# A change to a kernel

A Trainium2 kernel in raw Bass. Each change is traced through the code before it is run; then its result is given, and at the end why.

## The inputs

The reference program's inputs, by name, type and shape:

~~~text
x: float32 [4, 256, 256]
ctx_2048: float32 [4, 256, 256]
pos_BxS2: int32 [4, 256]
itok_BxS_4096_4607: int32 [4, 256]
L0_attn_wq: float32 [256, 256]
L0_attn_wk: float32 [256, 256]
L0_attn_wv: float32 [256, 256]
L0_attn_wo: float32 [256, 256]
L0_attn_fq1_w: float32 [16, 16]
L0_attn_fq1_b: float32 [16]
L0_attn_fq2_w: float32 [16, 16]
L0_attn_fq2_b: float32 [16]
L0_attn_fk1_w: float32 [16, 16]
L0_attn_fk1_b: float32 [16]
L0_attn_fk2_w: float32 [16, 16]
L0_attn_fk2_b: float32 [16]
L0_attn_norm_w: float32 [16]
L0_xattn_Wq: float32 [2048, 256]
L0_xattn_Wk: float32 [512, 256]
L0_xattn_Wv: float32 [512, 256]
L0_xattn_Wo: float32 [256, 2048]
L0_xattn_q_norm_w: float32 [128]
L0_xattn_k_norm_w: float32 [128]
L0_ffn_w_fc: float32 [640, 256]
L0_ffn_w_proj: float32 [256, 640]
L1_attn_in_proj_weight: float32 [1024, 256]
L1_attn_conv1d_weight: float32 [512, 4]
L1_attn_x_proj_weight: float32 [160, 512]
L1_attn_dt_proj_weight: float32 [512, 128]
L1_attn_dt_proj_bias: float32 [512]
L1_attn_A_log: float32 [512, 16]
L1_attn_D: float32 [512]
L1_attn_out_proj_weight: float32 [256, 512]
L1_xattn_Wq: float32 [256, 256]
L1_xattn_Wk: float32 [256, 256]
L1_xattn_Wv: float32 [256, 256]
L1_ffn_W_gate: float32 [16, 256]
L1_ffn_W_qkv: float32 [768, 256]
L2_attn_w_qkv: float32 [768, 256]
L2_attn_b_qkv: float32 [768]
L2_attn_w_out: float32 [256, 256]
L2_attn_b_out: float32 [256]
L2_xattn_Wq: float32 [256, 256]
L2_xattn_bq: float32 [256]
L2_xattn_Wkv: float32 [256, 512]
L2_xattn_bkv: float32 [512]
L2_xattn_Wp: float32 [256, 256]
L2_xattn_bp: float32 [256]
L2_ffn_router_w: float32 [8, 256]
L2_ffn_wg: float32 [8, 256, 256]
L2_ffn_wu: float32 [8, 256, 256]
L2_ffn_wd: float32 [8, 256, 256]
L3_attn_W_rvk: float32 [768, 256]
L3_attn_W_out: float32 [256, 256]
L3_attn_time_decay: float32 [256]
L3_attn_time_first: float32 [256]
L3_xattn_Wi: float32 [768, 16]
L3_xattn_bi: float32 [16]
L3_xattn_Wf: float32 [768, 16]
L3_xattn_bf: float32 [16]
L3_xattn_ln_scale: float32 [256]
L3_ffn_w_gate_up: float32 [2048, 256]
L3_ffn_w_down: float32 [256, 1024]
~~~

## The kernel

This version passes the check below. Parts that the changes do not touch are left out, as marked.

~~~python
from contextlib import ExitStack, contextmanager
import itertools
import numpy as np
import concourse.bass as bass
from concourse import mybir
P = 128
B, S, D = 4, 256, 256
TOK = B * S
NT = TOK // P
F32 = mybir.dt.float32
BF16 = mybir.dt.bfloat16
I32 = mybir.dt.int32
# ... lines 13 to 16 left out
AX = mybir.AxisListType
# ... lines 18 to 35 left out
def few(w, parts=P):
# ... lines 37 to 39 left out
def pack_weights(a):
# ... lines 41 to 61 left out
    L["L1_xattn"] = dict(wq=T("L1_xattn_Wq"), wk=channel_rows(np.ascontiguousarray(kv[:, 0].T)),
                         wv=channel_rows(np.ascontiguousarray(kv[:, 1].T)))
# ... lines 64 to 76 left out
    apart = np.zeros((16, 1), a["L3_xattn_bi"].dtype)
    L["L3_xattn"] = dict(wif=channel_rows(np.concatenate([a["L3_xattn_Wi"], np.zeros_like(a["L3_xattn_Wi"]),
                                                          a["L3_xattn_Wf"]], 1)),
                         bif=few(np.concatenate([a["L3_xattn_bi"].reshape(16, 1), apart,
# ... lines 81 to 84 left out
def shape_constants():
    p, j = np.arange(P)[:, None], np.arange(P)[None, :]
    f = np.float32
    inv_freq = (f(1.0) / np.power(f(10000.0), np.arange(0, P, 2, dtype=f) / f(P))).astype(f)
    return dict(
        ident=(p == j).astype(f),
        keep=(p <= j).astype(f),
        deny_q=np.where(j > p, f(NEG), f(0)),
# ... lines 93 to 98 stand in the diff
    at, n = {}, 0
    for k, v in parts.items():
        at[k] = (n, v.shape[1])
        n += v.shape[1]
    return np.ascontiguousarray(np.concatenate(list(parts.values()), 1).astype(np.float32, copy=False)), at
class Count:
# ... lines 105 to 112 left out
def places(g, ctx):
    def sb(name, shape, dtype=F32):
        g.count += 1
        return ctx.enter_context(g.nc.sbuf_tensor(f"{name}_{g.count}", shape, dtype))
    def pb(name, shape, dtype=F32):
        g.count += 1
        return ctx.enter_context(g.nc.psum_tensor(f"{name}_{g.count}", shape, dtype))
    return sb, pb
# ... lines 121 to 130 left out
def bcast(ap, n):
    return ap.unsqueeze(len(ap.shape)).to_broadcast([*ap.shape, n])
def mid(ap, n):
    return ap.unsqueeze(1).to_broadcast([ap.shape[0], n, *ap.shape[1:]])
# ... lines 135 to 138 left out
        sb, pb = places(g, ctx)
        ps = [pb(f"{name}_ps{i}", [P, 512]) for i in range(NB)]
# ... lines 141 to 223 left out
    Y, X, XT = g.Y, g.X, g.XT
    with ExitStack() as ctx:
        sb, pb = places(g, ctx)
# ... lines 227 to 229 left out
        ps = [pb(f"ln_ps{i}", [P, 4, P]) for i in range(4)]
# ... lines 231 to 295 left out
        sb, pb = places(g, ctx)
# ... lines 297 to 324 left out
def out_residual(g, src, w, kt, bias=None, scale=None):
    nc = g.nc
    with ExitStack() as ctx:
        sb, pb = places(g, ctx)
        ps = [pb(f"res_ps{i}", [P, 256]) for i in range(4)]
        with stage(g, "res_product res_summed res_biased res_stats") as (block, product, summed, biased, stats_made):
            @block.tensor
            def _(pe):
                for i in range(NT):
                    if i >= 4:
                        pe.wait_ge(summed, i - 3)
# ... lines 336 to 354 left out
def L0_attn(g, W):
    nc = g.nc
    with ExitStack() as ctx:
        sb, pb = places(g, ctx)
        q1, kT = sb("q1", [P, 2, TOK]), sb("kT", [P, 2, TOK])
# ... lines 360 to 362 left out
        with ExitStack() as ctx2:
# ... lines 364 to 372 left out
            for w, src, dst, bc in ((W("fq1"), q0, q1, 0), (W("fk1"), k0, k1, 2)):
                for m in range(2):
                    for n in range(2):
                        part = slice(n * 512, n * 512 + 512)
# ... lines 377 to 385 left out
def feature_products(g, W, q0, q1, k0, k1, kT, fb):
    nc = g.nc
    with ExitStack() as ctx:
        sb, pb = places(g, ctx)
        ps = [pb(f"fp_ps{i}", [P, 512]) for i in range(4)]
        with stage(g, "fp_product fp_multiplied") as (block, product, multiplied):
# ... lines 392 to 400 left out
            def _(dve):
                for i in range(8):
                    dve.wait_ge(product, i + 1)
                    a, dst, bc = ((q1, q1, 1), (k1, kT, 3))[i // 4]
                    m, part = i % 4 // 2, slice(i % 2 * 512, i % 2 * 512 + 512)
# ... lines 406 to 410 left out
def gqa(g, W, cos, sin):
# ... lines 412 to 415 left out
    N, U = 16 * B, 16 * B
    SCALE = 128 ** -0.5
    with ExitStack() as ctx:
        sb, pb = places(g, ctx)
        pj, pi = pb("gq_item", [P, 512]), pb("gq_item_t", [P, 4, P])
        sc = [pb(f"gq_s{i}", [P, 512]) for i in range(2)]
        pt = [pb(f"gq_t{i}", [P, 2, 256]) for i in range(2)]
        po, py = pb("gq_o", [P, 256]), pb("gq_y", [P, 2, 256])
# ... lines 424 to 453 left out
        with stage(g, "gq_proj gq_copied gq_weighted gq_sine gq_cosine gq_squared gq_reduced gq_rotated gq_mean "
# ... lines 455 to 484 left out
            def scores(c):
                b, u = c // 16, c % 16
                nc.tensor.wait_ge(item_stored, 12 * b + 6 + 2 * (u // 4))
                for t in range(2):
                    if c >= 1:
                        nc.tensor.wait_ge(exped, 2 * (c - 1) + t + 1)
                    nc.tensor.matmul(sc[t][:, :], QT[:, u, t * P:t * P + P], KT[b % 2][:, u // 4, :],
                                     start=True, stop=True).then_inc(scored, 1)
# ... lines 493 to 503 left out
            def outputs(c):
                b, u = c // 16, c % 16
                nc.tensor.wait_ge(evac_v, c + 1)
                nc.tensor.wait_ge(evac_a, c + 1)
                if c >= 1:
                    nc.tensor.wait_ge(stored, c)
                for k in range(4):
                    last = nc.tensor.matmul(po[:, :], V[b % 2][:, k, u // 4 * P:u // 4 * P + P], prT[c % 2][:, k, :],
                                            start=(k == 0), stop=(k == 3))
                last.then_inc(out_ready, 1)
# ... lines 514 to 592 left out
            def _(act):
                for s in range(U + LAG + 4):
# ... lines 595 to 602 left out
                    if 0 <= c < U:
# ... lines 604 to 607 left out
                        for t in range(2):
                            nc.scalar.activation(pr[c % 2][:, t, :], sc[t][:, :], ACT.Exp, bias=bias[:, c, t:t + 1],
                                                 scale=rq[b % 2][:, t, u:u + 1],
                                                 accum_out=sm[:, c, t:t + 1]).then_inc(exped, 1)
# ... lines 612 to 709 left out
        self.g, self.items, self.groups, self.coef, self.arrived = g, items, groups, coef, arrived
        sb, _ = places(g, ctx)
        n = max(groups) + 1
        self.count, self.ngroups = len(items), n
        self.part = sb("ta_part", [P, len(items)])
# ... lines 715 to 750 left out
        w, _, out = self.items[i]
# ... lines 752 to 761 left out
        sb, pb = places(g, ctx)
        tf = g.ternary.tf.rearrange("p (a b) -> p a b", a=2)
        tp = g.ternary.tp.rearrange("p (a b) -> p a b", a=5)
        sc, sall = g.ternary.scales, sb("ff_all", [P, 1])
        h = sb("ff_h", [P, 5, TOK])
        r = [sb(f"ff_r{i}", [P, 512]) for i in range(3)]
        ps = [pb(f"ff_ps{i}", [P, 512]) for i in range(3)]
        py = [pb(f"ff_y{i}", [P, 512]) for i in range(3)]
# ... lines 770 to 824 left out
        sb, pb = places(g, ctx)
# ... lines 826 to 832 left out
def selective_scan(g, W, delta, dx, xc, rows, bct, zs):
    nc = g.nc
    CT, NS, HT = 4, 16, 512
    U = 2 * NS * CT
    LAG = 4
    with ExitStack() as ctx:
        sb, pb = places(g, ctx)
# ... lines 840 to 947 left out
    G = B * 8
    wq, wk, wv = W("wq", 2), W("wk", 2), W("wv", 2)
    with ExitStack() as ctx:
        sb, pb = places(g, ctx)
        sc = [pb(f"bc_s{i}", [P, 512]) for i in range(4)]
        po = [pb(f"bc_o{i}", [P, S]) for i in range(2)]
# ... lines 954 to 959 left out
        kT, qT = ([sb(f"bc_{n}{i}", [P, 2, 16, P], BF16) for i in range(2)] for n in ("kT", "qT"))
# ... lines 961 to 1037 left out
            def out_turns(i):
                nc.tensor.wait_ge(out_stored, i + 1)
                if i >= 1:
                    nc.tensor.wait_ge(normed, i)
                for t in range(2):
                    last = nc.tensor.transpose(pt[:, t].rearrange("p h d -> p (h d)"), ob[i % 2][:, t * P:t * P + P],
                                               g.ident)
                last.then_inc(out_turned, 1)
# ... lines 1046 to 1130 left out
                def store_out(i):
                    dve.wait_ge(used, i + 1)
                    if i >= 2:
                        dve.wait_ge(out_turned, i - 1)
                    nc.vector.tensor_copy(ob[i % 2][:, :], po[i % 2][:, :]).then_inc(out_stored, 1)
# ... lines 1136 to 1186 left out
    U = B * 16
    wqkv, wg = W("wqkv", 2), W("wg", 2)
    with ExitStack() as ctx:
        sb, pb = places(g, ctx)
        sc = [pb(f"sh_s{i}", [P, 512]) for i in range(3)]
        ptb = [pb(f"sh_t{i}", [P, 512]) for i in range(2)]
        pt = [t[:, 0:384].rearrange("p (a b) -> p a b", a=3) for t in ptb]
        po = [pb(f"sh_o{i}", [P, S]) for i in range(2)]
        pot = pb("sh_ot", [P, 2, 4, 32])
        plg = pot[:].rearrange("p t h d -> p (t h d)")[:, 0:128].rearrange("p (t h) -> p t h", t=NT)
        qT, kT = sb("sh_q", [P, NT, 16, P], BF16), sb("sh_k", [P, NT, P], BF16)
# ... lines 1198 to 1235 left out
            def turn_keys(b):
                nc.tensor.wait_ge(kterms, b + 1)
                if b >= 2:
                    nc.tensor.wait_ge(kstored, b - 1)
                for t in range(2):
                    last = nc.tensor.transpose(po[b % 2][:, 64 * t:64 * t + 64].bitcast(BF16),
                                               kst[:, 2 * b + t].rearrange("p j d -> p (j d)"), g.ident_b)
                last.then_inc(kturned, 1)
# ... lines 1244 to 1281 left out
            def out_turns(i):
                nc.tensor.wait_ge(out_stored, i + 1)
                if i >= 1:
                    nc.tensor.wait_ge(normed, i)
                for t in range(2):
                    last = nc.tensor.transpose(pot[:, t].rearrange("p h d -> p (h d)"), ob[i % 2][:, t * P:t * P + P],
                                               g.ident)
                last.then_inc(out_turned, 1)
# ... lines 1290 to 1333 left out
                def store_keys(b):
                    act.wait_ge(kturned, b + 1)
                    nc.scalar.copy(kT[:, 2 * b:2 * b + 2, :].rearrange("p t n -> p (t n)"),
                                   po[b % 2][:, 0:P].bitcast(BF16)).then_inc(kstored, 1)
# ... lines 1338 to 1431 left out
                def store_out(i):
                    dve.wait_ge(used, i + 1)
                    if i >= 2:
                        dve.wait_ge(out_turned, i - 1)
                    nc.vector.tensor_copy(ob[i % 2][:, :], po[i % 2][:, :]).then_inc(out_stored, 1)
# ... lines 1437 to 1482 left out
        sb, pb = places(g, ctx)
        pj, sc, py = ([pb(f"si_{n}{i}", [P, 512]) for i in range(2)] for n in ("j", "s", "y"))
        pt, po = pb("si_t", [P, 2, S]), pb("si_o", [P, 2, S])
        qT, kT, oT = ([sb(f"si_{n}{i}", [P, 2, S]) for i in range(2)] for n in ("qT", "kT", "oT"))
# ... lines 1487 to 1510 left out
            def scores(b):
                nc.tensor.wait_ge(queries, 2 * b + 2)
                nc.tensor.wait_ge(keys, 2 * b + 2)
                if b >= 2:
                    nc.tensor.wait_ge(exped, 2 * b - 2)
                for t in range(2):
                    for k in range(2):
                        last = nc.tensor.matmul(sc[b % 2][:, t * S:t * S + S], qT[b % 2][:, k, t * P:t * P + P],
                                                kT[b % 2][:, k, :], start=(k == 0), stop=(k == 1))
                last.then_inc(scored, 1)
# ... lines 1521 to 1528 left out
            def outputs(b):
                nc.tensor.wait_ge(copied, b + 1)
                nc.tensor.wait_ge(values, b + 1)
                if b >= 1:
                    nc.tensor.wait_ge(stored, 2 * b)
                for c in range(2):
                    for k in range(2):
                        last = nc.tensor.matmul(po[:, c, :], v[b % 3][:, k, c * P:c * P + P], prT[b % 2][:, k, :],
                                                start=(k == 0), stop=(k == 1))
                last.then_inc(out_ready, 1)
# ... lines 1539 to 1621 left out
                def finish(b):
                    for t in range(2 * b, 2 * b + 2):
                        fin.add(t)
                    for t in range(2 * b, 2 * b + 2):
                        fin.observe(t)
# ... lines 1627 to 1646 left out
        sb, pb = places(g, ctx)
        qT, kT = sb("qT", [P, NT, 8, P], BF16), sb("kT", [P, NT, 8, P], BF16)
# ... lines 1649 to 1655 left out
    U = NT * 16
# ... lines 1657 to 1661 left out
        sb, pb = places(g, ctx)
        sc = [pb(f"qc_s{i}", [P, TOK]) for i in range(3)]
        po = [pb(f"qc_o{i}", [P, 256]) for i in range(2)]
# ... lines 1665 to 1692 left out
            def scores(u):
                t, h = u // 16, u % 16
                e = slice(64 * (h % 2), 64 * (h % 2) + 64)
                if u >= 3:
                    nc.tensor.wait_ge(exped, u - 2)
                for n in range(2):
                    last = nc.tensor.matmul(sc[u % 3][:, n * 512:n * 512 + 512], qT[e, t, h // 2, :],
                                            kT[e, 4 * n:4 * n + 4, h // 2, :], start=True, stop=True)
                last.then_inc(scored, 1)
            def outputs(u):
                t, h = u // 16, u % 16
                nc.tensor.wait_ge(turned[u % R], 16 * (u // R + 1))
                if h == 0 and t >= 2:
                    nc.tensor.wait_ge(normed, t - 1)
                for k in range(NT):
                    last = nc.tensor.matmul(po[t % 2][:, 16 * h:16 * h + 16], prT[u % R][:, k, :].bitcast(F16),
                                            vi[:, h // 8, k, 16 * (h % 8):16 * (h % 8) + 16], start=(k == 0), stop=(k == NT - 1))
                last.then_inc(used, 1)
# ... lines 1711 to 1803 left out
    sb, _ = places(g, ctx)
# ... lines 1805 to 1815 left out
    wgu, wd, sc, router = g.wgu, g.wd, g.ahead.scales, W("router", 2)
    with ExitStack() as ctx:
        sb, pb = places(g, ctx)
# ... lines 1819 to 1828 left out
        pgu, pt, py, px = ([pb(f"x_{n}{i}", [P, 512]) for i in range(2)] for n in ("pgu", "pt", "py", "px"))
# ... lines 1830 to 1927 left out
                def keep(i):
                    n, e = spreads[i]
                    act.wait_ge(spread, i + 1)
                    nc.scalar.copy(mb[:, e, n * 512:n * 512 + 512], buffer(i)[:, :]).then_inc(kept_act, 1)
# ... lines 1932 to 1996 left out
                def keep(i):
                    n, e = spreads[i]
                    dve.wait_ge(spread, i + 1)
                    nc.vector.tensor_copy(mb[:, e, n * 512:n * 512 + 512], buffer(i)[:, :]).then_inc(kept_dve, 1)
# ... lines 2001 to 2066 left out
def L3_attn(g, W, weights):
    nc = g.nc
    rvk, wout, td, tf = W("rvk", 2), W("wout", 2), W("td"), W("tf")
    HT = 512
    units = [(hf, m) for hf in range(2) for m in range(2)]
    with ExitStack() as ctx:
        sb, pb = places(g, ctx)
        kp = [pb(f"dm_k{i}", [P, HT]) for i in range(2)]
        vp = [pb(f"dm_vr{i}", [P, HT]) for i in range(4)]
        ps = [pb(f"dm_out{i}", [P, 256]) for i in range(2)]
# ... lines 2077 to 2082 left out
        before = lambda x, u: x[:, u, :, 0:S]
# ... lines 2084 to 2246 left out
def L3_xattn(g, W, weights):
    nc = g.nc
    U, G = B * 16, B * 4
    wif, bias, ln = W("wif", 6), W("bif"), W("ln")
    ahead = g.ahead
    with ExitStack() as ctx:
        sb, pb = places(g, ctx)
        sc = [pb(f"mc_s{i}", [P, 512]) for i in range(3)]
        pm = [pb(f"mc_m{i}", [P, 512]) for i in range(2)]
        po = [pb(f"mc_o{i}", [P, S]) for i in range(2)]
        pot = pb("mc_ot", [P, 2, 4, 32])
# ... lines 2258 to 2260 left out
        qm = [g.gap[:, 0:4096].rearrange("p (j c s) -> p j c s", j=8, c=2), sb("mc_qm", [P, 8, 2, S])]
# ... lines 2262 to 2266 left out
        parts = sb("mc_parts", [P, TOK], BF16)
# ... lines 2268 to 2271 left out
        with stage(g, "mc_ctx_in mc_gates mc_gstored mc_softplus mc_F mc_a mc_M mc_fm mc_parts mc_chain mc_turned mc_at mc_floor "
# ... lines 2273 to 2317 left out
            def scores(u):
# ... lines 2319 to 2323 left out
                c, t0 = hd // 8, b * S
# ... lines 2325 to 2334 left out
            def outputs(i):
# ... lines 2336 to 2350 left out
            def out_turns(i):
                nc.tensor.wait_ge(out_stored, i + 1)
                if i >= 1:
                    nc.tensor.wait_ge(done, i)
                for t in range(2):
                    last = nc.tensor.transpose(pot[:, t].rearrange("p h d -> p (h d)"), ob[i % 2][:, t * P:t * P + P],
                                               g.ident)
                last.then_inc(out_turned, 1)
# ... lines 2359 to 2395 left out
            def _(act):
# ... lines 2397 to 2402 left out
                def sum_weights(first, last):
                    for i in range(first, last):
                        if i >= 1:
                            act.wait_ge(ahead_sum, i)
                        nc.scalar.activation(ahead.low[0][:], ahead.items[i][0], ACT.Abs,
                                             accum_out=ahead.part[:, i:i + 1]).then_inc(ahead_sum, 1)
# ... lines 2409 to 2422 left out
                def store_out(i):
                    act.wait_ge(used, i + 1)
                    if i >= 2:
                        act.wait_ge(out_turned, i - 1)
                    nc.scalar.copy(ob[i % 2][:, :], po[i % 2][:, :]).then_inc(out_stored, 1)
# ... lines 2428 to 2465 left out
            def _(dve):
# ... lines 2467 to 2548 left out
                for u in range(U + 6):
                    if u < U:
# ... lines 2551 to 2553 left out
                        nc.vector.tensor_tensor(w[u % 8], sc[u % 3][:, 0:384].rearrange("p (a b) -> p a b", a=3),
                                                E[u % 3][:, :].rearrange("p (a b) -> p a b", a=3),
                                                ALU.mult).then_inc(weighted, 1)
# ... lines 2557 to 2580 left out
    sb, _ = places(g, ctx)
# ... lines 2582 to 2584 left out
    for group, (w, dst) in enumerate(((W("gu"), flat(g.wgu)), (W("dn"), flat(g.wdn)))):
# ... lines 2586 to 2590 left out
def L3_ffn(g, W, weights, result):
    nc = g.nc
    FF = 1024
    with ExitStack() as ctx:
        sb, pb = places(g, ctx)
        wgu, wdn, sc = g.wgu, g.wdn, g.ahead.scales
# ... lines 2597 to 2607 left out
        py = [pb(f"f3_y{i}", [P, 256]) for i in range(2)]
        with stage(g, "f3_cin f3_x_scaled f3_x_made f3_x_turned f3_x_stored f3_product f3_silu f3_h f3_chain f3_rounded f3_q "
# ... lines 2610 to 2614 left out
            def _(pe):
# ... lines 2616 to 2643 left out
                def down(t):
                    pe.wait_ge(hT_ready, t + 1)
                    if t >= 2:
                        pe.wait_ge(fin.summed, t - 1)
# ... lines 2648 to 2692 left out
            def _(dve):
# ... lines 2694 to 2707 left out
                def add(t):
                    dve.wait_ge(y_ready, t + 1)
                    nc.vector.scalar_tensor_tensor(g.Y[:, t, :], py[t % 2][:, :], out[:, t:t + 1], g.X[:, t, :],
                                                   ALU.mult, ALU.add).then_inc(fin.summed, 1)
# ... lines 2712 to 2749 left out
class RopeAhead:
# ... lines 2751 to 2757 left out
        sb, _ = places(g, ctx)
# ... lines 2759 to 2765 left out
    def scratch(self, ctx):
        sb, _ = places(self.g, ctx)
        self.pf = sb("rope_pf", [P, 16])
        self.f, self.n = (sb(f"rope_{x}", [P, 16, 64]) for x in "fn")
    def find_angles(self, link, angles):
# ... lines 2771 to 2774 left out
        link(nc.vector.tensor_tensor(f[:], bcast(pf[:, :], 64), mid(self.g.inv_freq, 16), ALU.mult))
# ... lines 2776 to 2790 left out
        nc.vector.tensor_scalar(c[:], c[:], -1.0, np.pi / 2, ALU.mult, ALU.add).then_inc(angles, 1)
    def take_sines(self, angles, sines):
        nc = self.g.nc
        nc.scalar.wait_ge(angles, 1)
        nc.scalar.activation(self.cos[:], self.cos[:], ACT.Sin).then_inc(sines, 1)
        nc.scalar.activation(self.sin[:], self.sin[:], ACT.Sin).then_inc(sines, 1)
class LanesAhead:
    CHUNKS = 8
    def __init__(self, g, ctx, n):
# ... lines 2800 to 2810 stand in the diff
            if k >= 2:
                nc.sync.wait_ge(summed, k)
            nc.sync.dma_start(self.w[k % 2][:, 1:1 + n], self.g.a["lanes"][:, k * n:k * n + n]).then_inc(arrived[k % 2], 16)
    def sum_chunk(self, k, arrived, summed):
        nc = self.g.nc
        if k == 0:
            nc.vector.memset(self.w[0][:, 0:1], 0.0).then_inc(summed, 1)
        nc.vector.wait_ge(arrived[k % 2], 16 * (k // 2 + 1))
        nc.vector.wait_ge(summed, k + 1)
        to = self.part[:, :] if k == self.CHUNKS - 1 else self.w[(k + 1) % 2][:, 0:1]
        nc.vector.tensor_reduce(to, self.w[k % 2][:, :], AX.X, ALU.add, apply_absolute_value=True).then_inc(summed, 1)
    def turn(self, summed, turned):
        nc = self.g.nc
        nc.tensor.wait_ge(summed, self.CHUNKS + 1)
        nc.tensor.transpose(self.ps[0:1, 0:32], self.part[:, :], self.g.ident[0:32, 0:32]).then_inc(turned, 1)
    def add_lanes(self, turned, chain, total):
        nc, row = self.g.nc, self.row
        link = Count(nc.vector, chain)
        nc.vector.wait_ge(turned, 1)
        link(nc.vector.tensor_copy(row[:].rearrange("p a b -> p (a b)"), self.ps[0:1, 0:32]))
        for m in (8, 4, 2):
            link(nc.vector.tensor_tensor(row[:, :, 0:m], row[:, :, 0:m], row[:, :, m:2 * m], ALU.add))
        nc.vector.tensor_tensor(row[:, :, 0:1], row[:, :, 0:1], row[:, :, 1:2], ALU.add).then_inc(total, 1)
    def spread(self, total, turned):
        nc = self.g.nc
        nc.tensor.wait_ge(total, 1)
        nc.tensor.matmul(self.ps[:, 32:34], self.g.ones[0:1, :], self.row[:, :, 0], start=True, stop=True).then_inc(turned, 1)
    def keep(self, turned, total):
        nc = self.g.nc
        nc.vector.wait_ge(turned, 2)
        nc.vector.tensor_copy(self.sums[:, :], self.ps[:, 32:34]).then_inc(total, 1)
        nc.vector.wait_ge(total, 2)
class FirstTernary:
    PIECES = 4
    def __init__(self, g, W, ctx, gap, arrived):
        self.g, self.arrived = g, arrived
        sb, _ = places(g, ctx)
# ... lines 2848 to 2853 left out
    def piece(self, k):
        half = slice(k % 2 * 640, k % 2 * 640 + 640)
# ... lines 2856 to 2861 left out
    def compare(self, k, limits, made, lower):
        nc = self.g.nc
        i, w, _ = self.piece(k)
        if k == 0:
            nc.gpsimd.wait_ge(limits, 2)
            nc.gpsimd.wait_ge(self.g.weights_in, self.arrived)
# ... lines 2868 to 2880 left out
        sb, _ = places(g, ctx)
# ... lines 2882 to 2893 left out
def turned_out(g, y, w):
    nc = g.nc
    with ExitStack() as ctx:
        sb, pb = places(g, ctx)
        ps = [pb(f"to_ps{i}", [P, 256]) for i in range(2)]
        pt = [pb(f"to_pt{i}", [P, 4, P]) for i in range(2)]
        yt = [sb(f"to_yt{i}", [P, 4, P]) for i in range(2)]
        with stage(g, "to_turned to_stored to_product to_summed to_stats") as (
                block, turned, stored, product, summed, stats_made):
            @block.tensor
            def _(pe):
                for i in range(NT + 1):
# ... lines 2906 to 2911 left out
                    if i >= 1:
                        t = i - 1
                        pe.wait_ge(stored, t + 1)
                        if t >= 2:
                            pe.wait_ge(summed, t - 1)
# ... lines 2917 to 2928 left out
            def _(dve):
                for t in range(NT + 1):
                    if t < NT:
                        dve.wait_ge(product, t + 1)
                        nc.vector.scalar_tensor_tensor(g.Y[:, t, :], ps[t % 2][:, :], 1.0, g.X[:, t, :], ALU.mult,
                                                       ALU.add).then_inc(summed, 1)
                    if t >= 1:
                        dve.wait_ge(summed, t)
                        tile_stats(g, t - 1).then_inc(stats_made, 1)
                dve.wait_ge(stats_made, NT)
def scan_inputs(g, W, xc, zs, delta, dx, bct, rows):
    nc = g.nc
    win, xp, dtw, cw, dtb = W("win", 2), W("xp", 4), W("dt"), W("cw", 4), W("dtb")
    CT, HT = 4, 512
    with ExitStack() as ctx:
        sb, pb = places(g, ctx)
# ... lines 2945 to 2948 left out
        part = lambda hf: slice(hf * HT, hf * HT + HT)
        batches = lambda t, hf, m: t[:, m, part(hf)].rearrange("p (b t) -> p b t", b=2)
        FEW = 2 + CT + CT
        with stage(g, "si_xproduct si_tap si_conv si_silu si_zproduct si_zstored si_mproduct si_mstored si_dx") as (
# ... lines 2953 to 3009 left out
            def _(act):
# ... lines 3011 to 3014 left out
                def silu(hf, m):
                    i = CT * hf + m
                    act.wait_ge(conv, 3 * i + 3)
                    nc.scalar.activation(xc[:, m, part(hf)], xc[:, m, part(hf)], ACT.Silu).then_inc(silud, 1)
# ... lines 3019 to 3021 left out
                def arrived(j):
                    act.wait_ge(mproduct, j + 1)
                    return mps[j % 3]
                def store_rank(hf):
                    nc.scalar.copy(low[:, part(hf)], arrived(FEW * hf)[:, :]).then_inc(mstored, 1)
                    nc.scalar.copy(bc[:, part(hf)], arrived(FEW * hf + 1)[0:32, :]).then_inc(mstored, 1)
                def store_steps(hf):
                    for t in range(CT):
                        nc.scalar.copy(bct[:, CT * hf + t, :], arrived(FEW * hf + 2 + t)[:, 0:32]).then_inc(mstored, 1)
# ... lines 3031 to 3080 left out
class Finish:
    NAMES = "fi_product fi_summed fi_stats fi_var fi_std fi_chain fi_x fi_turned fi_stored"
    def __init__(self, g, ctx, sems, ps, pt, before=None, scale=1.0):
        self.g, self.ps, self.pt, self.scale = g, ps, pt, scale
        self.before = g.X if before is None else before
        (self.product, self.summed, self.stats, self.var, self.std, self.chain, self.x, self.turned, self.stored) = sems
        sb, _ = places(g, ctx)
# ... lines 3088 to 3128 left out
    def turn(self, half):
        nc, g = self.g.nc, self.g
        nc.tensor.wait_ge(self.x, 4 * half + 4)
        for c in range(2):
            if half == 1:
                nc.tensor.wait_ge(self.stored, c + 1)
            for j in range(4):
                last = nc.tensor.transpose(self.pt[c][:, j * P:j * P + P], g.X[:, 4 * half + j, c * P:c * P + P], g.ident)
            last.then_inc(self.turned, 1)
# ... lines 3138 to 3142 left out
def quantized_inputs(g, W, qT, kT, vi, sq, wp, ahead):
# ... lines 3144 to 3148 left out
    with ExitStack() as ctx:
        sb, pb = places(g, ctx)
# ... lines 3151 to 3161 left out
        with stage(g, "qi_bias qi_product qi_stored qi_turned qi_rounded qi_zeroed qi_kscaled qi_first qi_rest qi_second "
# ... lines 3163 to 3170 left out
            def _(pe):
# ... lines 3172 to 3180 left out
                def turn(i):
                    src, p = (kc, i) if i < PAIRS else (qc, i - PAIRS)
                    pe.wait_ge(stored, 4 * (i // PAIRS) + 2 * (p // 2) + 2)
                    if i >= 3:
                        pe.wait_ge(rounded, i - 2)
                    for t in range(2):
                        for m in range(2):
                            at = (2 * p + t) * P
                            last = nc.tensor.transpose(tps[i % 3][:, t, m * P:m * P + P], src[:, m, at:at + P], g.ident)
                    last.then_inc(turned, 1)
# ... lines 3191 to 3204 left out
            def _(act):
# ... lines 3206 to 3220 left out
                def sum_weights(first, last):
                    for i in range(first, last):
                        if i >= 1:
                            act.wait_ge(ahead_sum, i)
                        nc.scalar.activation(ahead.low[0][:], ahead.items[i][0], ACT.Abs,
                                             accum_out=ahead.part[:, i:i + 1]).then_inc(ahead_sum, 1)
# ... lines 3227 to 3242 left out
                act.wait_ge(g.weights_in, ahead.arrived)
# ... lines 3244 to 3254 left out
            def _(pool):
# ... lines 3256 to 3271 left out
                nc.gpsimd.tensor_tensor(g.X[:], g.X[:], mid(bp, NT), ALU.add).then_inc(x_biased, 1)
# ... lines 3273 to 3282 left out
            def _(dve):
# ... lines 3284 to 3329 left out
                dve.wait_ge(g.weights_in, ahead.arrived)
                nc.vector.tensor_reduce(ahead.part[:, SPLIT:], ahead.rest, AX.X, ALU.add,
                                        apply_absolute_value=True).then_inc(ahead_reduced, 1)
                ahead.thresholds(pa, ahead_total, link)
            @block.sync
            def _(sp):
                def turn_keys(p):
                    sp.wait_ge(k_made, p + 1)
                    for t in range(2):
                        sp.dma_start(kT[:, 2 * p + t], ks[p][:, 16 * t:16 * t + 16].rearrange("p h j d -> p (h j d)"),
                                     transpose=True).then_inc(landed[p], 16)
# ... lines 3341 to 3346 left out
                for p in range(PAIRS):
                    turn_keys(p)
                for p in range(PAIRS):
                    turn_queries(p)
                for m in range(2):
                    sp.wait_ge(v_made, m + 1)
                    sp.dma_start(vi[:, m], vb[:, m, :], transpose=True).then_inc(v_out, 16)
                for p in range(PAIRS):
                    sp.wait_ge(landed[p], 64)
# ... lines 3356 to 3379 stand in the diff
            @block.gpsimd
# ... lines 3381 to 3389 stand in the diff
                            nc.gpsimd.memset(x[:, :, :, 16:32], 0.0).then_inc(blank, 1)
            def turn_keys(b):
                if b >= 1:
                    nc.tensor.wait_ge(stated, 2 * b)
                for c in range(2):
                    last = nc.tensor.transpose(pst[:, c, :], kT[:, c, b * S:b * S + P], g.ident)
                last.then_inc(keys_turned, 1)
# ... lines 3397 to 3434 stand in the diff
                if i >= 1:
                    nc.tensor.wait_ge(done, i)
                for t in range(2):
                    last = nc.tensor.transpose(pot[:, t].rearrange("p h d -> p (h d)"), ob[i % 2][:, t * P:t * P + P],
                                               g.ident)
                last.then_inc(out_turned, 1)
# ... lines 3441 to 3463 stand in the diff
                    act.wait_ge(keys_turned, b + 1)
                    if b >= 1:
                        act.wait_ge(summed, b)
                    nc.scalar.copy(kd[:], pst[:, 0:2, :]).then_inc(keys_stored, 1)
                def store_out(i):
                    act.wait_ge(used, i + 1)
                    if i >= 2:
# ... lines 3471 to 3515 stand in the diff
    with ExitStack() as ctx:
        sb, pb = places(g, ctx)
        g.X, g.Y, g.XT, g.CT = sb("X", [P, NT, D]), sb("Y", [P, NT, D]), sb("XT", [P, 2, TOK]), sb("CT", [P, 2, TOK])
        g.stats = sb("stats", [P, NT, 6])
        g.consts = sb("consts", [P, sum(n for _, n in const_at.values())])
        width = max(spans[i][1] + spans[i + 1][1] for i in range(len(spans) - 1))
        region = sb("weights", [P, width])
        g.wbuf = [region[:, 0:n] if i % 2 == 0 else region[:, width - n:width] for i, (_, n) in enumerate(spans)]
        const = lambda n: g.consts[:, const_at[n][0]:const_at[n][0] + const_at[n][1]]
        g.ident = const("ident")
        g.keep = const("keep")
        g.deny_q = const("deny_q")
# ... lines 3528 to 3533 stand in the diff
        keep3 = sb("keep3", [P, 3, P])
        g.keep3 = keep3[:, :, :]
        ident_b = sb("ident_b", [P, P], BF16)
        g.ident_b = ident_b[:, :]
        deny_b, deny_kb, third_b = sb("deny_b", [P, P], BF16), sb("deny_kb", [P, P], BF16), sb("third_b", [P, 32], BF16)
# ... lines 3539 to 3546 left out
        def weights_of(i):
            def W(name, k=None):
                n0, n = parts[i][name]
# ... lines 3550 to 3555 left out
        g.lanes = LanesAhead(g, ahead, 640 * D // 16)
# ... lines 3557 to 3560 left out
        with stage(g, "keep_made") as (block, keep_made):
            @block.vector
            def _(dve):
                nc.vector.tensor_copy(keep3[:, 0, :], g.keep).then_inc(keep_made, 1)
                nc.vector.tensor_copy(keep3[:, 1, :], g.ones).then_inc(keep_made, 1)
                nc.vector.tensor_copy(keep3[:, 2, :], g.keep).then_inc(keep_made, 1)
# ... lines 3567 to 3575 left out
        for i in range(first, last + 1):
# ... lines 3577 to 3582 left out
            arrived = 16 * got if i < last else None
# ... lines 3584 to 3603 left out
def layouts(inputs):
    a = {k: np.asarray(v) for k, v in inputs.items()}
    packed = pack_weights(a)
    blocks, spans, parts, n0 = [], [], [], 0
# ... lines 3608 to 3617 left out
    arrays = dict(x=tm(a["x"]), xT=cm(a["x"]), ctx=tm(a["ctx_2048"]), ctxT=cm(a["ctx_2048"]),
                  pos=pt(a["pos_BxS2"]), itok=pt(a["itok_BxS_4096_4607"]), consts=consts,
                  lanes=np.ascontiguousarray(np.concatenate(
# ... lines 3621 to 3623 left out
def kernel(**inputs):
    import concourse.bacc as bacc
    from concourse.bass_utils import run_bass_kernel_spmd
    arrays, parts, spans, const_at = layouts(inputs)
# ... lines 3628 to 3635 left out
~~~

## The check

Each version is built for the chip and then run in the instruction-level simulator with its race detector on. The run must end, and the outputs must be finite and agree with the reference within bounds. A version can fail by a data race, a semaphore race, a deadlock, NaN or inf, wrong values, a read of memory that it has not written, or a refusal by the build. The simulator fills memory that was never written with NaN and refuses most reads of bytes that still belong to an earlier tile.

## Change 1, to the kernel above

~~~diff
--- before.py
+++ after.py
@@ -93,6 +93,8 @@
         deny_k=np.where(p > j, f(-NEG), f(0)),
         third=((p % 32 == np.arange(32)[None, :]) & (p < 96)).astype(f),
         eighth=(p // 16 == np.arange(8)[None, :]).astype(f),
+        paired=(p // 16 == np.array([0, 2, 4, 6, 1, 3, 5, 7])[None, :]).astype(f),
+        parity=(p // 16 % 2 == np.arange(2)[None, :]).astype(f),
         inv_freq=rows(inv_freq), ones=np.ones((P, P), f),
         rank=rows(np.arange(16, 0, -1).astype(f)))
 def pack(parts):
@@ -2800,11 +2802,11 @@
         self.g, self.n = g, n // self.CHUNKS
         sb, _ = places(g, ctx)
         self.sums = sb("lane_sums", [P, 2])
-    def scratch(self, ctx):
-        sb, pb = places(self.g, ctx)
+    def scratch(self, ctx, ps):
+        sb, _ = places(self.g, ctx)
         self.w = [sb(f"lane_w{i}", [32, 1 + self.n]) for i in range(2)]
         self.part, self.row = sb("lane_part", [32, 1]), sb("lane_row", [1, 2, 16])
-        self.ps = pb("lane_ps", [P, 64])
+        self.ps = ps
     def fetch(self, arrived, summed):
         nc, n = self.g.nc, self.n
         for k in range(self.CHUNKS):
@@ -3356,24 +3358,26 @@
                 sp.wait_ge(v_out, 32)
 def chunked_core(g, q, kT, v, o, lanes):
     nc = g.nc
-    U = B * 16
-    G = U // 4
+    G = B * 4
     with ExitStack() as ctx:
         sb, pb = places(g, ctx)
-        sc = [pb(f"cc_s{i}", [P, 2, P]) for i in range(3)]
+        sc = pb("cc_s", [P, 4, 4, P])
         po = [pb(f"cc_o{i}", [P, S]) for i in range(2)]
         pot, pst = pb("cc_ot", [P, 2, 4, 32]), pb("cc_st", [P, 4, P])
-        qm = [sb(f"cc_qm{i}", [P, 8, 2, S]) for i in range(2)]
-        w = [sb(f"cc_w{i}", [P, 2, P]) for i in range(8)]
+        qm = [sb(f"cc_qm{i}", [P, 2, 2, S]) for i in range(2)]
+        w = [sb(f"cc_w{i}", [P, 4, 2, P]) for i in range(2)]
         ob = [sb(f"cc_ob{i}", [P, S]) for i in range(2)]
         kd = sb("cc_kd", [P, 2, P])
         state = [sb(f"cc_state{i}", [P, 2, 8, 32]) for i in range(2)]
-        lanes.scratch(ctx)
+        lanes.scratch(ctx, pst[:, 0, 0:64])
+        lane_chunk = {i: k for k, i in enumerate((1, 3, 5, 7, 9, 11, 13, 14))}
         with stage(g, "cc_zeroed cc_blank cc_q_masked cc_keys_turned cc_keys_stored cc_summed cc_state cc_scored cc_weighted "
                       "cc_used cc_out_stored cc_out_turned cc_done cc_lane_even cc_lane_odd cc_lane_summed cc_lane_turned "
                       "cc_lane_chain cc_lane_total") as (
                 block, zeroed, blank, q_masked, keys_turned, keys_stored, summed, stated, scored, weighted,
                 used, out_stored, out_turned, done, lane_even, lane_odd, lane_summed, lane_turned, lane_chain, lane_total):
+            def group(i):
+                return i // 4, i % 4 // 2, i % 2
             @block.sync
             def _(sp):
                 lanes.fetch((lane_even, lane_odd), lane_summed)
@@ -3381,9 +3385,9 @@
             def _(pool):
                 for b in range(B):
                     if b >= 2:
-                        pool.wait_ge(scored, 16 * (b - 1))
-                    for j in range(8):
-                        nc.gpsimd.tensor_scalar(qm[b % 2][:, j], q[:, :, b * S:b * S + S], g.eighth[:, j:j + 1], 0.25,
+                        pool.wait_ge(scored, 4 * (b - 1))
+                    for r in range(2):
+                        nc.gpsimd.tensor_scalar(qm[b % 2][:, r], q[:, :, b * S:b * S + S], g.parity[:, r:r + 1], 0.25,
                                                 ALU.mult, ALU.mult).then_inc(q_masked, 1)
                     if b == 0:
                         for x in state:
@@ -3397,38 +3401,40 @@
             def sum_keys(b):
                 nc.tensor.wait_ge(keys_stored, b + 1)
                 for c in range(2):
-                    last = nc.tensor.matmul(pst[:, 2 + c, :], kd[:, c, :], v[:, 2 * b, 8 * c:8 * c + 8, :], start=True, stop=True)
+                    for r in range(2):
+                        last = nc.tensor.matmul(pst[:, 2 + c, 64 * r:64 * r + 64], kd[:, c, :], v[:, 2 * b, 8 * c + r:8 * c + 8:2, :],
+                                                start=True, stop=True)
                 last.then_inc(summed, 1)
-            def scores(u):
-                b, h = u // 16, u % 16
-                if u >= 3:
-                    nc.tensor.wait_ge(weighted, u - 2)
-                if h < 8:
-                    nc.tensor.wait_ge(q_masked, 8 * b + h + 1)
-                c = h // 8
+            def scores(i):
+                b, c, r = group(i)
+                nc.tensor.wait_ge(q_masked, 2 * b + r + 1)
+                if i >= 1:
+                    nc.tensor.wait_ge(weighted, i)
                 for t in range(2):
                     t0 = b * S + t * P
-                    last = nc.tensor.matmul(sc[u % 3][:, t, :], kT[:, c, t0:t0 + P], qm[b % 2][:, h % 8, c, t * P:t * P + P],
-                                            start=True, stop=True)
+                    for j in range(4):
+                        e = slice(32 * j, 32 * j + 32)
+                        last = nc.tensor.matmul(sc[:, j, t, :], kT[e, c, t0:t0 + P],
+                                                qm[b % 2][e, r, c, t * P:t * P + P], start=True, stop=True)
                 last.then_inc(scored, 1)
             def outputs(i):
-                b, c = i // 4, i % 4
-                nc.tensor.wait_ge(weighted, 4 * i + 4)
+                b, c, r = group(i)
+                nc.tensor.wait_ge(weighted, i + 1)
                 if i == 0:
                     nc.tensor.wait_ge(zeroed, 2)
                     nc.tensor.wait_ge(blank, 2)
-                if c == 0:
+                if i % 4 == 0:
                     nc.tensor.wait_ge(stated, 2 * b + 2)
                 if i >= 2:
                     nc.tensor.wait_ge(out_stored, i - 1)
-                for h in range(4):
-                    nc.tensor.matmul(po[i % 2][32 * h:32 * h + 16, 0:P], v[:, 2 * b, 4 * c + h, :], w[(4 * i + h) % 8][:, 0, :],
+                for j in range(4):
+                    nc.tensor.matmul(po[i % 2][32 * j:32 * j + 16, 0:P], v[:, 2 * b, 8 * c + 2 * j + r, :], w[i % 2][:, j, 0, :],
                                      start=True, stop=True)
-                nc.tensor.matmul(po[i % 2][:, P:S], state[b % 2][:, c // 2, 4 * (c % 2):4 * (c % 2) + 4, :],
-                                 q[:, c // 2, b * S + P:b * S + S], start=True, stop=False)
-                for h in range(4):
-                    last = nc.tensor.matmul(po[i % 2][32 * h:32 * h + 16, P:S], v[:, 2 * b + 1, 4 * c + h, :],
-                                            w[(4 * i + h) % 8][:, 1, :], start=False, stop=True)
+                nc.tensor.matmul(po[i % 2][:, P:S], state[b % 2][:, c, 4 * r:4 * r + 4, :],
+                                 q[:, c, b * S + P:b * S + S], start=True, stop=False)
+                for j in range(4):
+                    last = nc.tensor.matmul(po[i % 2][32 * j:32 * j + 16, P:S], v[:, 2 * b + 1, 8 * c + 2 * j + r, :],
+                                            w[i % 2][:, j, 1, :], start=False, stop=True)
                 last.then_inc(used, 1)
             def out_turns(i):
                 nc.tensor.wait_ge(out_stored, i + 1)
@@ -3441,23 +3447,22 @@
             @block.tensor
             def _(pe):
                 turn_keys(0)
-                for i in range(U + 6):
-                    if i == 56:
-                        lanes.turn(lane_summed, lane_turned)
-                    if i == 62:
-                        lanes.spread(lane_total, lane_turned)
-                    if i < U:
+                for i in range(G + 2):
+                    if i < G:
                         scores(i)
-                    if i == 1:
+                    if i == 0:
                         sum_keys(0)
-                    if i % 16 == 8 and i + 16 < U:
-                        turn_keys(i // 16 + 1)
-                    if i % 16 == 11 and i + 16 < U:
-                        sum_keys(i // 16 + 1)
-                    if i >= 2 and (i - 2) % 4 == 3 and i - 2 < U:
-                        outputs((i - 2) // 4)
-                    if i >= 4 and (i - 4) % 4 == 3 and i - 4 < U:
-                        out_turns((i - 4) // 4)
+                    if i % 4 == 2 and i + 4 < G:
+                        turn_keys(i // 4 + 1)
+                    if i % 4 == 3 and i + 4 < G + 3 and i < G - 1:
+                        sum_keys(i // 4 + 1)
+                    if 1 <= i <= G:
+                        outputs(i - 1)
+                    if i >= 2:
+                        out_turns(i - 2)
+                pe.wait_ge(stated, 2 * B)
+                lanes.turn(lane_summed, lane_turned)
+                lanes.spread(lane_total, lane_turned)
             @block.scalar
             def _(act):
                 def store_keys(b):
@@ -3471,45 +3476,42 @@
                         act.wait_ge(out_turned, i - 1)
                     nc.scalar.copy(ob[i % 2][:, :], po[i % 2][:, :]).then_inc(out_stored, 1)
                 store_keys(0)
-                for u in range(U + 3):
-                    if u % 16 == 9 and u + 16 < U:
-                        store_keys(u // 16 + 1)
-                    if u >= 3 and (u - 3) % 4 == 3 and u - 3 < U:
-                        store_out((u - 3) // 4)
+                for i in range(G + 1):
+                    if i >= 1:
+                        store_out(i - 1)
+                    if i % 4 == 2 and i + 4 < G:
+                        store_keys(i // 4 + 1)
             def finish(i):
-                b, c = i // 4, i % 4
+                b, c, r = group(i)
                 nc.vector.wait_ge(out_turned, i + 1)
-                nc.vector.tensor_copy(o[:, 2 * b:2 * b + 2, 4 * c:4 * c + 4, :], pot[:, :, :, 0:16]).then_inc(done, 1)
+                nc.vector.tensor_copy(o[:, 2 * b:2 * b + 2, 8 * c + r:8 * c + 8:2, :], pot[:, :, :, 0:16]).then_inc(done, 1)
             def store_state(b):
                 nc.vector.wait_ge(summed, b + 1)
                 if b >= 2:
                     nc.vector.wait_ge(used, 4 * (b - 1))
                 for c in range(2):
                     nc.vector.scalar_tensor_tensor(state[b % 2][:, c, :, 0:16], pst[:, 2 + c, :].rearrange("p (h d) -> p h d", h=8),
-                                                   0.25, bcast(g.eighth, 16), ALU.mult, ALU.mult).then_inc(stated, 1)
+                                                   0.25, bcast(g.paired, 16), ALU.mult, ALU.mult).then_inc(stated, 1)
             @block.vector
             def _(dve):
                 for i in range(2):
                     nc.vector.memset(po[i][:, :], 0.0).then_inc(zeroed, 1)
-                for u in range(U + 6):
-                    if u < U:
-                        dve.wait_ge(scored, u + 1)
-                        if u >= 8 and u % 4 == 0:
-                            dve.wait_ge(used, u // 4 - 1)
-                        nc.vector.tensor_tensor(w[u % 8][:], sc[u % 3][:], g.keep3[:, 0:3:2, :], ALU.mult).then_inc(weighted, 1)
-                    if u == 2:
+                for i in range(G + 2):
+                    if i < G:
+                        dve.wait_ge(scored, i + 1)
+                        if i >= 2:
+                            dve.wait_ge(used, i - 1)
+                        nc.vector.tensor_tensor(w[i % 2][:], sc[:, :, 0:2], mid(g.keep3[:, 0:3:2, :], 4), ALU.mult).then_inc(weighted, 1)
+                    if i == 0:
                         store_state(0)
-                    if u % 16 == 13 and u + 16 < U:
-                        store_state(u // 16 + 1)
-                    if u >= 6 and (u - 6) % 4 == 3 and u - 6 < U:
-                        finish((u - 6) // 4)
-                    if u % 6 == 5 and u // 6 < lanes.CHUNKS:
-                        lanes.sum_chunk(u // 6, (lane_even, lane_odd), lane_summed)
-                    if u == 58:
-                        lanes.add_lanes(lane_turned, lane_chain, lane_total)
-                    if u == 65:
-                        lanes.keep(lane_turned, lane_total)
-                dve.wait_ge(done, G)
+                    if i % 4 == 3 and i < G - 1:
+                        store_state(i // 4 + 1)
+                    if i >= 2:
+                        finish(i - 2)
+                    if i in lane_chunk:
+                        lanes.sum_chunk(lane_chunk[i], (lane_even, lane_odd), lane_summed)
+                lanes.add_lanes(lane_turned, lane_chain, lane_total)
+                lanes.keep(lane_turned, lane_total)
 def program(nc, a, out, parts, spans, const_at, first=0, last=11):
     g = Core()
     g.nc = nc
@@ -3528,6 +3530,7 @@
         g.deny_k = const("deny_k")
         g.third = const("third")
         g.eighth = const("eighth")
+        g.paired, g.parity = const("paired"), const("parity")
         g.inv_freq = const("inv_freq")
         g.ones = const("ones")
         g.rank = const("rank")
~~~

### Trace

1. Hunks, in order.
- Constants: `paired` [P,8] and `parity` [P,2] are added, 10 columns or 40 bytes per partition.
- `LanesAhead.scratch`: `self.ps` is now passed in instead of allocated.
- Allocation: `sc` becomes one [P,4,4,P] PSUM tensor. `qm` is [P,2,2,S] x2 and `w` is [P,4,2,P] x2. The lanes use `pst[:, 0, 0:64]`. `lane_chunk` and `group` are new.
- Pool: masks by parity, two per batch.
- PE: `sum_keys`, `scores` and `outputs` are rewritten. The loop has 18 trips, with the lane work at its end.
- ACT: the loop is counted in groups.
- DVE: `finish`, `store_state` and the loop are rewritten, and `dve.wait_ge(done, G)` is gone.
- `program`: `g.paired, g.parity` are set.

2. Space. `sc` is 4*4*128*4 = 8192 bytes, four banks. With one bank each for two `po`, `pot` and `pst`, the sum is 8 of 8. Before it was 3+2+1+1+1 = 8. In SBUF, `qm` falls from 2*16 KiB to 2*4 KiB and `w` stays at 8 KiB. The 40 bytes of constants persist through all stages. No total can be formed for the others, but the growth is small.

3. Head mapping. Partition p of chunk c is head 8c + p//16. Row strip `e = slice(32 * j, 32 * j + 32)` holds heads 8c+2j and 8c+2j+1, and `parity[:, r:r+1]` keeps head 8c+2j+r. `outputs` multiplies with `v[:, 2 * b, 8 * c + 2 * j + r, :]`, the same head. `finish` writes `o[..., 8 * c + r:8 * c + 8:2, :]`, whose element j is 8c+r+2j. For r=1 the slice is 1,3,5,7, so it has four heads.

4. State mapping. `sum_keys` puts heads 8c+r+2j at slot 4r+j. `paired` for slot 4r+j is 2j+r, from [0,2,4,6,1,3,5,7]. `state[b % 2][:, c, 4 * r:4 * r + 4, :]` has slots j=0..3 at width 32, so head j lands on output rows 32j on. That matches `po[32 * j:32 * j + 16]`. The factor 0.25 is in both `qm` and the state. Values agree.

5. Do the score matmuls collide in PSUM? Row strips 0, 32, 64 and 96 are different row tiles, and the Trainium skill's tiling and PSUM text says writes from different row tiles into one bank collide. The output `sc[:, j, t, :]` starts at byte 2048j + 512t, so strip j always writes bank j. That line closes the question. The t=1 matmul clears bits of bank j with `start=True`, but no sum is open there and the t=0 data stays.

6. Accumulation in `po`. Four matmuls write columns 0:P in four separate quadrants. The state matmul then starts over all quadrants in P:S, and the four head matmuls use `start=False` on bits it has just set. Rows 16..31 of each quadrant are zero: columns 0:P from the memset behind `zeroed` 2, columns P:S from blank state slots behind `blank` 2. The two starts in `sum_keys` share a bank with no later accumulation, so they are harmless.

7. New DVE operand. `sc[:, :, 0:2]` is [P,4,2,P], `mid(g.keep3[:, 0:3:2, :], 4)` is [P,4,2,P] with step 0 first, and `w[i % 2][:]` has the same shape. That is three free dims. Only one input is PSUM, and reading several banks in one instruction is allowed. Both selected planes of `keep3` are `keep`. Columns t=2,3 are never read.

8. Single `sc`. `scores(i)` waits `weighted >= i`, which DVE reaches after reading group i-1. `w[i % 2]` at i=2 waits `used` 1, which is outputs(0). At i=15 it waits `used` 14, outputs(13). `po[i % 2]` waits `out_stored >= i - 1`. Pool at b=2 waits `scored` 4, batch 0's last group; at b=3 it waits 8. `scores(4)` waits `q_masked` 3, batch 1's first mask. All fit.

9. Deadlock, first trips. PE: turn_keys(0), scores(0), sum_keys(0). DVE 0: weighted 1, store_state(0) gives `stated` 2. PE 1: scores(1), outputs(0). PE 2: scores(2), turn_keys(1) on `stated` 2, outputs(1), out_turns(0) on `out_stored` 1. ACT 2: store_out(1) on `used` 2, then store_keys(1). PE 3: scores(3), sum_keys(1) on `keys_stored` 2; ACT needs only outputs(1), already issued. DVE 3: store_state(1) on `summed` 2, then finish(1) on `out_turned` 2; PE 3 needs only `weighted` 3 for outputs(2), and `done` 1. It advances.

10. Middle and last trips. At 7, store_state(2) waits `used` 4 (PE 4) and `summed` 3. sum_keys(2) waits ACT 6, which waits outputs(5) from PE 6, which waits `weighted` 6 from DVE 5. No cycle. turn_keys runs at 2, 6, 10 and sum_keys and store_state at 3, 7, 11, so `stated` ends at 8. PE 16 does outputs(15) and out_turns(14); PE 17 does out_turns(15); DVE 17 does finish(15).

11. Lane buffer in `pst`. Can `lanes.turn` overwrite something still read? `pe.wait_ge(stated, 2 * B)` covers every DVE read, and sum_keys(3) already waited `keys_stored` 4 for ACT's last read. Chunk sums at 1,3,...,13,14 bring `lane_summed` to 9, as `CHUNKS + 1` asks. `fetch` k=2 waits 2, reached after chunk 0. Then `turned` 1, `total` 1, `turned` 2, `total` 2 alternate PE and DVE on that bank.

12. `pst` otherwise: turn_keys(b) waits `stated` 2b, ACT waits `keys_turned`, sum_keys waits `keys_stored`, DVE waits `summed`. Engines take turns. For `pot`, out_turns(i) waits `done` i.

13. The removed `dve.wait_ge(done, G)`. Is finish(15)'s write of `o` complete at stage end? No wait reads `done` 16 now. After it on the same queue come the `turned` waits, six DVE operations and `nc.vector.wait_ge(total, 2)`. The skill calls VectorE's queue strict FIFO, and a later operation does not start until the pipe empties unless not held. `keep` follows a PE round trip and its completion is waited for. The copy is covered through later completions rather than its own count. How the detector credits that, and what the stage exit does, is in unprinted lines; this stays a small risk.

14. Forecast. Mapping, counts, banks and shapes close. The riskiest new access is the four row-tiled score matmuls, closed by `sc[:, j, t, :]` giving one bank per strip. The residue is the last `o` copy, ordered through later completions rather than its own count. The version is expected to pass.

Verdict before the run: it passes the check (chance of passing: 82 in 100).

### Result

The version passed the check. It also gave the right result on a Trainium2 chip.

## Why change 1 passed

A near version failed with a data race:

~~~text
PsumBankConflict: PSUM bank conflict (core 0): DVE READ(cc_s_49) and the earlier PE WRITE(cc_s_49) both use PSUM bank 0, partitions 0-31, and nothing orders them: the earlier instruction is PE instruction #67 and engine DVE is only synchronized with PE instructions through #58.
Prior Instruction I-446 :  PE Matmult out=[dt.float32@cc_s_49_set+384:[[2048, 128], [1, 128]]] in=[dt.float32@cc_qm0_54_set+640:[[1024, 32], [1, 128]], dt.float32@kT_24_set+128:[[2048, 32], [1, 128]]] start_tensor_calc=True stop_tensor_calc=True tile_size=(32, 128) tile_position=(0, 0) 
[cut]
~~~

From that version to this one (the hunks that bear on the fault; 5 others are left out):

~~~diff
--- before.py
+++ after.py
@@ -3363,5 +3362,5 @@
     with ExitStack() as ctx:
         sb, pb = places(g, ctx)
-        sc = pb("cc_s", [P, 4, 2, 2, P])
+        sc = pb("cc_s", [P, 4, 4, P])
         po = [pb(f"cc_o{i}", [P, S]) for i in range(2)]
         pot, pst = pb("cc_ot", [P, 2, 4, 32]), pb("cc_st", [P, 4, P])
@@ -3410,11 +3409,11 @@
                 b, c, r = group(i)
                 nc.tensor.wait_ge(q_masked, 2 * b + r + 1)
-                if i >= 2:
-                    nc.tensor.wait_ge(weighted, i - 1)
+                if i >= 1:
+                    nc.tensor.wait_ge(weighted, i)
                 for t in range(2):
                     t0 = b * S + t * P
                     for j in range(4):
                         e = slice(32 * j, 32 * j + 32)
-                        last = nc.tensor.matmul(sc[:, j, i % 2, t, :], kT[e, c, t0:t0 + P],
+                        last = nc.tensor.matmul(sc[:, j, t, :], kT[e, c, t0:t0 + P],
                                                 qm[b % 2][e, r, c, t * P:t * P + P], start=True, stop=True)
                 last.then_inc(scored, 1)
@@ -3505,5 +3502,5 @@
                         if i >= 2:
                             dve.wait_ge(used, i - 1)
-                        nc.vector.tensor_tensor(w[i % 2][:], sc[:, :, i % 2], mid(g.keep3[:, 0:3:2, :], 4), ALU.mult).then_inc(weighted, 1)
+                        nc.vector.tensor_tensor(w[i % 2][:], sc[:, :, 0:2], mid(g.keep3[:, 0:3:2, :], 4), ALU.mult).then_inc(weighted, 1)
                     if i == 0:
                         store_state(0)
~~~

The tightest place is the single score buffer. PE writes it and DVE reads it in all four banks. Before its matmuls, `scores(i)` has `nc.tensor.wait_ge(weighted, i)` for i >= 1. Group i's matmuls are therefore issued only after DVE's multiply of group i-1 has completed. In the other direction `dve.wait_ge(scored, i + 1)` holds the read.

The near version had `sc = pb("cc_s", [P, 4, 2, 2, P])` and waited only `weighted, i - 1` from i = 2. It treated `i % 2` as two buffers, but both halves of strip j lie in the same 2 KiB bank j. The named matmul writes `cc_s_49_set+384`, which is strip 0, `i % 2` = 1, t = 1. Its operands `cc_qm0_54_set+640` (r = 1, c = 0, t = 1) and `kT_24_set+128` give group 1. The read is likely DVE's multiply of group 0: other bytes, same bank 0, partitions 0-31.

The rule is in the message and on the PSUM page: two engines must be ordered per bank and quadrant, not per address. The row-tiled matmuls are a separate risk, closed because `sc[:, j, t, :]` gives each row strip its own bank.

The trace in hindsight. Step 8 decided it: `scores(i)` waits `weighted >= i`, the line whose weaker form failed in the near run. The last step ranked the row-tiled matmuls as riskier. Step 5 closes those soundly, but the near run failed on the PE and DVE pair of step 8. Step 6 miscounts in one place: `sum_keys` issues four matmuls with `start=True` into the `pst` bank (two for each c), not two. They are still harmless, since none of them is accumulated onto. The recount agrees: 8 banks, `stated` 8, `lane_summed` 9, `used` 14 at i = 15, six DVE operations after `finish(15)`. Step 13 rested on unprinted lines for the last copy into `o`. The pass shows that the detector accepts it here, and the chip run gave the right result. Which rule orders that copy remains unproved.

To carry over. When score buffers are re-cut so that alternate halves share a PSUM bank, check that the writing engine waits for the other engine's latest read of that bank and quadrant, not only for the read of the same bytes.
